# A change to a kernel

A Trainium2 kernel in raw Bass. Each change is traced through the code before it is run; then its result is given, and at the end why.

## The inputs

From the reference program:

~~~python
kernel_name = 'mk_vit_tower_postln_d1_tok_img768_r4_71e3e2'
~~~

The reference program's inputs, by name, type and shape:

~~~text
x: float32 [16, 3, 96, 96]
L0_tok_Wp: float32 [192, 768]
L0_tok_bp: float32 [192]
L0_attn_w_qkv: float32 [192, 2304]
L0_attn_w_out: float32 [768, 192]
L0_attn_b_out: float32 [192]
L0_ffn_Wqk: float32 [192, 384]
L0_ffn_bqk: float32 [384]
L0_ffn_Wv: float32 [3, 192, 64]
L0_ffn_bv: float32 [3, 64]
L0_ffn_conv_w: float32 [64, 1, 3]
L0_ffn_conv_b: float32 [64]
L0_ffn_glob: float32 [4, 64]
L0_ffn_pos_bias: float32 [64, 64]
L0_ffn_Wg1: float32 [192, 32]
L0_ffn_bg1: float32 [32]
L0_ffn_Wg2: float32 [32, 3]
L0_ffn_bg2: float32 [3]
L0_ffn_Wp: float32 [192, 192]
L0_ffn_bp: float32 [192]
~~~

## The kernel

This version passes the check below. Parts that the changes do not touch are left out, as marked.

~~~python
from contextlib import ExitStack
import concourse.bass as bass
from concourse import mybir
F32 = mybir.dt.float32
F32R = mybir.dt.float32r
BF16 = mybir.dt.bfloat16
ALU = mybir.AluOpType
ACT = mybir.ActivationFunctionType
AX = mybir.AxisListType
# ... lines 10 to 16 stand in the diff
PAIRS, HD = 6, 64
SCALE = 0.125
WINDOW_SIDE = 32
NEG = -1.0e30
C_IDENT, C_CAUSAL, C_OUTSIDE, C_EPS, C_MEAN = 0, 128, 164, 165, 166
C_END = C_MEAN + 128
B_TOK, B_OUT, B_FFN, B_QK, B_CONVW, B_CONVB, B_G1 = 0, 2, 4, 6, 10, 13, 14
B_END = 15
F_GATE = 512
F_VAL = F_GATE + 128
F_PROJ = F_VAL + DIM
F_END = F_PROJ + DUP
TOK_PIECES = [slice(0, 1), slice(1, 3), slice(3, 6)]
# ... lines 30 to 56 stand in the diff
    with ExitStack() as ctx:
        def sb(name, shape, dt=F32):
            return ctx.enter_context(nc.sbuf_tensor(name, shape, dt))
        def sem(name):
            return ctx.enter_context(nc.semaphore(name))
# ... lines 62 to 67 left out
        wqk_f = sb("wqk_f", [128, PAIRS, NCH, 256])
# ... lines 69 to 71 left out
        wv_hi = sb("wv_hi", [128, NCH, PATCH], F32R)
        wv_lo = sb("wv_lo", [128, PATCH], F32R)
# ... lines 74 to 77 left out
        ffn_hi = sb("ffn_hi", [128, NCH, F_END], F32R)
        ffn_lo = sb("ffn_lo", [128, F_END], F32R)
        fg2_w = sb("fg2_w", [33, 3])
        bv_all = sb("bv_all", [128, DIM])
        bias = sb("bias", [128, B_END])
        const = sb("const", [128, C_END])
        bfc = sb("bfc", [128, 128 + 2 * TOK], BF16)
        zeros = sb("zeros", [128, 256], BF16)
        posb = sb("posb", [128, TOK])
        posmask = sb("posmask", [128, TOK])
# ... lines 88 to 100 stand in the diff
        qc_t = sb("qc_t", [HD, 2, GT])
        v_t = [sb("v_t", [128, TILES, PATCH])[:],
               x_f[:].rearrange("p g k t -> p (g k t)")[:, 0:TILES * PATCH].rearrange("p (j d) -> p j d", d=PATCH)]
# ... lines 104 to 126 stand in the diff
        proj = [ctx.enter_context(nc.psum_tensor(f"proj{i}", [128, 512], F32)) for i in range(3)]
        score = [ctx.enter_context(nc.psum_tensor(f"score{i}", [128, 512], F32)) for i in range(2)]
        trans = ctx.enter_context(nc.psum_tensor("trans", [128, TILES, 2, SLOT], F32))
        outp = [ctx.enter_context(nc.psum_tensor(f"outp{i}", [128, 512], F32)) for i in range(2)]
        embed_bank = [[proj[0], proj[1]], [score[0], score[1]]]
        ld_const, ld_wv, ld_wo, ld_ffn, ld_small = (sem(s) for s in ("ld_const", "ld_wv", "ld_wo", "ld_ffn", "ld_small"))
        ld_x = [sem(f"ld_x{n}") for n in range(len(X_PIECES))]
        ld_tok = [sem(f"ld_tok{n}") for n in range(len(TOK_PIECES))]
        ld_qk = [sem(f"ld_qk{p}") for p in range(PAIRS // 2)]
        ld_bias = sem("ld_bias")
        st_out, zeros_s = sem("st_out"), sem("zeros_s")
        zeroed = sem("zeroed")
# ... lines 139 to 148 stand in the diff
        attended = sem("attended")
        q_s, k_s = sem("q_s"), sem("k_s")
        v_s = sem("v_s")
# ... lines 152 to 175 stand in the diff
                plan("q", key, (q_s, key + 1))
                plan("k", key, (k_s, key + 1))
            elif kind == "v":
                for half in range(2):
# ... lines 180 to 191 stand in the diff
                n_fv += 1
                plan("fv", key, (fv_s, n_fv))
            elif kind == "lg":
                plan("lg", key, (logit_s, key + 1))
            elif kind == "warm":
# ... lines 197 to 206 stand in the diff
        def _(sp):
            for n, ks in enumerate(TOK_PIECES):
                sp.dma_start(tw_f[:, ks], tok_w[:, ks]).then_inc(ld_tok[n], 16)
                sp.dma_start(x_f[:, 0, ks], x_t[:, 0, ks]).then_inc(ld_x[n], 16)
# ... lines 211 to 214 left out
            for n in range(PAIRS // 2):
                sp.dma_start(wqk_f[:, 2 * n:2 * n + 2], w_qk[:, 2 * n:2 * n + 2]).then_inc(ld_qk[n], 16)
                if n == 0:
                    sp.dma_start(wv_f[:], w_v).then_inc(ld_wv, 16)
                    sp.dma_start(bfc[:], bf_consts).then_inc(ld_const, 16)
                    sp.dma_start(const[:], consts).then_inc(ld_const, 16)
            sp.dma_start(wo_f[:], w_out).then_inc(ld_wo, 16)
            sp.dma_start(ffn_f[:], f_w).then_inc(ld_ffn, 16)
            sp.dma_start(fg2_w[:], f_g2).then_inc(ld_small, 16)
            sp.dma_start(bv_all[:], f_bv).then_inc(ld_small, 16)
# ... lines 225 to 242 stand in the diff
                nc.gpsimd.tensor_tensor(hi[64:128, 1], raw[64:128, 1], hi[64:128, 1].bitcast(F32),
                                        ALU.subtract).then_inc(done, 1)
                pool.wait_ge(done, before + 2)
# ... lines 246 to 251 stand in the diff
            pool.wait_ge(ffn_hi_s, 1)
            lo_part(ffn_lo[:], ffn_hi[:], ffn_f[:], ffn_lo_s, 0)
        @block.scalar
        def _(act):
            act.preload_act_table_set("natural_log_exp_and_others")
            for n, (g, ks) in enumerate(X_PIECES):
# ... lines 258 to 261 left out
                nc.scalar.activation(x_hi[:, g, ks], x_f[:, g, ks], ACT.Copy).then_inc(x_hi_s, 1)
            def raw_hi(n):
                act.wait_ge(ld_qk[n], 16)
                nc.scalar.activation(wqk_hi[:, 2 * n:2 * n + 2], wqk_f[:, 2 * n:2 * n + 2],
# ... lines 266 to 275 stand in the diff
                if n >= QK_RING:
                    act.wait_ge(scored, n - QK_RING + 1)
                for which, (dst, name, done) in enumerate(((q_t, "q", q_s), (k_t, "k", k_s))):
                    act.wait_ge(projected, uses[(name, n)] + 1)
# ... lines 280 to 285 left out
            def exp_scores(n):
# ... lines 287 to 289 left out
                nc.scalar.activation(e_t[:, n % 2], d_t[:, n % 2], ACT.Exp, scale=SCALE).then_inc(exped, 1)
                if ENTRIES[n][0] == "attn":
                    nc.scalar.activation(z_t[:, n], mx_t[:, n, 1], ACT.Exp, scale=-SCALE).then_inc(zeroed_key, 1)
            def copy_transposed(n):
# ... lines 294 to 300 stand in the diff
                dst = o_hi[:, g, p] if kind == "attn" else y_hi[:, g, p]
                nc.scalar.activation(dst, outp[n % 2][:, 0:GT], ACT.Copy).then_inc(o_hi_s, 1)
            def weights_hi(n):
                if n in QK_STEPS:
# ... lines 305 to 311 left out
                else:
                    act.wait_ge(ld_ffn, 16)
                    nc.scalar.activation(ffn_hi[:], ffn_f[:], ACT.Copy).then_inc(ffn_hi_s, 1)
            def copy_values(g, j):
# ... lines 316 to 339 stand in the diff
                    nc.scalar.activation(g1_t[0:32, :, dup, 0:TOK], src, ACT.Relu,
                                         bias=bias[0:32, B_G1:B_G1 + 1]).then_inc(g1_s, 1)
            def gate_exps(g):
                act.wait_ge(gate_d, g + 1)
# ... lines 344 to 346 left out
            for kind, *a in STEPS:
# ... lines 348 to 355 left out
                elif kind == "v":
                    copy_values(*a)
                elif kind == "wts":
# ... lines 359 to 370 stand in the diff
                    gate_exps(*a)
        @block.vector
        def _(dve):
            nc.vector.memset(zeros[:], 0.0).then_inc(zeros_s, 1)
            chain = [0]
            def link(ins):
                chain[0] += 1
                ins.then_inc(dve_chain, 1)
                dve.wait_ge(dve_chain, chain[0])
# ... lines 380 to 387 left out
            def values_lo():
                dve.wait_ge(wv_hi_s, 1)
                nc.vector.tensor_tensor(wv_lo[:], wv_f[:, 0], wv_hi[:, 0].bitcast(F32),
                                        ALU.subtract).then_inc(wv_lo_s, 1)
                nc.vector.tensor_tensor(wv_hi[64:128, 1], wv_f[64:128, 1], wv_hi[64:128, 1].bitcast(F32),
                                        ALU.subtract).then_inc(wv_lo_s, 1)
            def embedding_lo(g):
# ... lines 395 to 411 stand in the diff
                dve.wait_ge(scored, n + 1)
                if kind == "attn":
                    link(nc.vector.tensor_reduce(mx_t[:, n, 0], s, AX.X, ALU.max))
                    link(nc.vector.tensor_scalar(mx_t[:, n, 1], mx_t[:, n, 0], 0.0, None, ALU.max))
# ... lines 416 to 421 left out
            def normalise(n):
# ... lines 423 to 425 left out
                if kind == "attn":
# ... lines 427 to 429 left out
                    link(nc.vector.reciprocal(sm_t[:, n, 2], sm_t[:, n, 1]))
                else:
                    link(nc.vector.reciprocal(sm_t[:, n, 1], sm_t[:, n, 0]))
                    dve.wait_ge(gated, 3 * g + 3)
# ... lines 434 to 447 stand in the diff
                hi, lo = (o_hi[:, g, p], o_lo[:, g, p]) if kind == "attn" else (y_hi[:, g, p], y_lo[:, g, p])
                nc.vector.tensor_tensor(lo, outp[n % 2][:, 0:GT], hi.bitcast(F32), ALU.subtract).then_inc(o_lo_s, 1)
            def convolve(n):
# ... lines 451 to 464 left out
            def gate(g):
# ... lines 466 to 489 left out
                link(nc.vector.tensor_tensor(t[6], t[4], keep, ALU.mult))
                link(nc.vector.tensor_reduce(s[7], t[6], AX.X, ALU.add))
                link(nc.vector.reciprocal(s[0], s[7]))
                link(nc.vector.tensor_tensor(t[7], t[6], wide(s[0]), ALU.mult))
# ... lines 494 to 534 stand in the diff
                elif kind == "s":
                    shift_scores(*a)
                elif kind == "norm":
                    normalise(*a)
                elif kind == "t":
# ... lines 540 to 551 stand in the diff
                    gate(*a)
                elif kind == "h":
                    dve.wait_ge(ld_bias, 16)
# ... lines 555 to 567 stand in the diff
                    ins = nc.tensor.matmul(out, a, b, start=(n == 0), stop=(n == len(ops) - 1))
                return ins
            def take(kind, key):
                n = uses[(kind, key)]
                if n >= 3:
                    pe.wait_ge(*freed_by[n - 3])
                return proj[n % 3]
            def warm(n, count):
                b = take("warm", n)
                for _ in range(count):
                    ins = nc.tensor.matmul(b[:, 0:256], zeros[:, 0:128], zeros[:], start=True, stop=True)
                ins.then_inc(projected, 1)
# ... lines 580 to 585 stand in the diff
                    pe.wait_ge(tok_lo, n + 1)
                for k in range(ks.start, ks.stop):
                    for m in range(NCH):
                        cols = slice(128 * m, 128 * m + 128)
                        for z, (a, b) in enumerate(((tw_hi, x_hi), (tw_hi, x_lo), (tw_lo, x_hi))):
                            ins = nc.tensor.matmul(embed_bank[g][m][:, 0:GT], a[:, k, cols], b[:, g, k],
# ... lines 592 to 595 left out
            def project_qk(n):
                kind, g, p = ENTRIES[n]
                if kind == "attn":
# ... lines 599 to 601 left out
                    w_hi, w_lo = wqk_hi[:, p], wqk_lo[:, p]
                else:
                    pe.wait_ge(h1_lo_s, NCH * g + NCH)
                    pe.wait_ge(ffn_lo_s, 2)
                    w_hi, w_lo = (w[..., 256 * p:256 * p + 256] for w in (ffn_hi, ffn_lo))
# ... lines 607 to 614 stand in the diff
                pe.wait_ge(k_s, n + 1)
                pe.wait_ge(q_s, n + 1)
                if n == 0:
                    pe.wait_ge(h_lo_s, NCH * GROUPS)
# ... lines 619 to 630 left out
                for im in range(GI):
                    cols = slice(TOK * im, TOK * im + TOK)
                    for h in range(2):
                        rows = slice(HD * h, HD * h + HD)
                        q = qc_t[:, 0, cols] if (kind, p, h) == ("ffn", 0, 0) else q_t[rows, n % QK_RING, cols]
                        ins = nc.tensor.matmul(score[n % 2][64 * h:64 * h + TOK, cols], q, k_t[rows, n % QK_RING, cols],
                                               start=False, stop=True, skip_group_check=True)
                ins.then_inc(scored, 1)
# ... lines 639 to 653 stand in the diff
                if kind == "attn":
                    pe.wait_ge(v_s, 2 * TILES * (g + 1))
                else:
                    pe.wait_ge(fv_s, 2 * g + 2)
                val = v_t[g] if kind == "attn" else fv_t[:, TILES * g:TILES * g + TILES]
# ... lines 659 to 715 stand in the diff
                pe.wait_ge(g1_s, 2 * g + 2)
                for im in range(GI):
                    ins = nc.tensor.matmul(b[:, 3 * im:3 * im + 3], g1_t[:, im].rearrange("p d s -> p (d s)"),
                                           fg2_w[:], start=True, stop=True)
                ins.then_inc(projected, 1)
            def expert_values(g, z):
                pe.wait_ge(h1_lo_s, NCH * g + NCH)
# ... lines 723 to 733 stand in the diff
                    project_qk(*a)
                elif kind == "warm":
                    warm(a[0], WARM)
# ... lines 737 to 742 left out
                elif kind == "v":
                    values(*a)
                elif kind == "out":
# ... lines 746 to 753 stand in the diff
                    logits(*a)
                elif kind == "fv":
                    expert_values(*a)
# ... lines 757 to 773 left out
    for col, name in ((B_TOK, "L0_tok_bp"), (B_OUT, "L0_attn_b_out"), (B_FFN, "L0_ffn_bp")):
# ... lines 775 to 814 left out
~~~

## The check

Each version is built for the chip and then run in the instruction-level simulator with its race detector on. The run must end, and the outputs must be finite and agree with the reference within bounds. A version can fail by a data race, a semaphore race, a deadlock, NaN or inf, wrong values, a read of memory that it has not written, or a refusal by the build. The simulator fills memory that was never written with NaN and refuses most reads of bytes that still belong to an earlier tile.

## Change 1, to the kernel above

~~~diff
--- before.py
+++ after.py
@@ -10,7 +10,6 @@
 IMAGES, TOK, SLOT = 16, 36, 64
 GROUPS, GI = 2, 8
 GT = GI * TOK
-TILES = GI // 2
 DIM, NCH = 192, 2
 DUP = 256
 PATCH, PK = 768, 6
@@ -30,27 +29,34 @@
 X_PIECES = [(0, ks) for ks in TOK_PIECES] + [(1, slice(0, 3)), (1, slice(3, 6))]
 QK_STEPS = (0, 2, 3)
 WARM_UP, WARM = 20, 8
+TILE_IMAGES = [(0, 3), (3, 6), (6, 8)]
+TILES = len(TILE_IMAGES)
+ROWS = 3 * TOK
+FV_TILES = [(0, 1), (2,)]
 QK_RING = 3
 ENTRIES = ([("attn", g, p) for g in range(GROUPS) for p in range(PAIRS)]
            + [("ffn", g, p) for g in range(GROUPS) for p in range(2)])
 ENTRY_OF = {e: n for n, e in enumerate(ENTRIES)}
 ORDER = """
 h 0, wts 0, qk 0, h 1, wts 1, qk 1, v 0 0, wts 2
-v 0 1, s 0, norm 0, v 0 2, v 0 3, wts 3, qk 2, s 1
+v 0 1, s 0, norm 0, v 0 2, wts 3, qk 2, s 1
 norm 1, t 0, wts 4, qk 3, s 2, t 1, pv 0, wts 5
-norm 2, qk 4, pv 1, s 3, t 2, norm 3, v 1 0, pv 2
-v 1 1, qk 5, s 4, t 3, v 1 2, v 1 3, norm 4, qk 6
+rows 0, norm 2, qk 4, pv 1, s 3, t 2, norm 3, v 1 0, pv 2
+v 1 1, qk 5, s 4, t 3, v 1 2, norm 4, qk 6
 pv 3, s 5, t 4, norm 5, qk 7, s 6, qk 8, t 5
-norm 6, pv 4, pv 5, s 7, t 6, norm 7, out 0 0, out 0 1
-s 8, pv 6, t 7, qk 9, norm 8, mean 0, qk 10, s 9
-pv 7, t 8, norm 9, warm 0, var 0, pv 8, h1 0, qk 11
-t 9, s 10, norm 10, gate 0, fv 0 0, fv 0 1, lg 0, qk 12
+norm 6, pv 4, pv 5, s 7, t 6, norm 7, out 0 0, st 0 0
+out 0 1, ap 0 0, st 0 1, out 0 2, ap 0 1, st 0 2, s 8, pv 6
+t 7, ap 0 2, qk 9, norm 8, tr 0, h1 0, qk 10, s 9
+pv 7, t 8, norm 9, pv 8, qk 11, gate 0
+t 9, s 10, norm 10, fv 0 0, fv 0 1, lg 0, qk 12
 s 11, t 10, qk 13, norm 11, pv 9, pv 10, t 11, s 12
-norm 12, pv 11, s 13, t 12, out 1 0, norm 13, out 1 1, pv 12
-t 13, mean 1, pv 13, var 1, out2 0 0, out2 0 1, h1 1, mean2 0
-qk 14, gate 1, fv 1 0, fv 1 1, lg 1, qk 15, warm 1, s 14
-s 15, norm 14, var2 0, warm 2, h2 0, t 14, norm 15, pv 14
-t 15, pv 15, out2 1 0, out2 1 1, mean2 1, var2 1, h2 1
+norm 12, pv 11, s 13, t 12, out 1 0, norm 13, st 1 0, out 1 1
+ap 1 0, st 1 1, out 1 2, ap 1 1, st 1 2, ap 1 2, pv 12, t 13
+tr 1, h1 1, pv 13, out2 0 0, st2 0 0, out2 0 1, ap2 0 0, st2 0 1
+qk 14, gate 1, out2 0 2, fv 1 0, fv 1 1, lg 1, ap2 0 1, st2 0 2
+qk 15, s 14, ap2 0 2, tr2 0, s 15, norm 14, fin 0, t 14
+norm 15, pv 14, t 15, pv 15, out2 1 0, st2 1 0, out2 1 1, st2 1 1
+ap2 1 0, out2 1 2, st2 1 2, ap2 1 1, ap2 1 2, tr2 1, fin 1
 """
 STEPS = [(w[0], *map(int, w[1:])) for w in (t.split() for t in ORDER.replace("\n", ",").split(",")) if w]
 def vit_tower(nc, x_t, tok_w, w_qk, w_v, w_out, f_w, f_g2, f_bv, pos_bias, biases, consts, bf_consts, out_t):
@@ -88,13 +94,11 @@
         ident = const[:, C_IDENT:C_IDENT + 128]
         outside = const[:, C_OUTSIDE:C_OUTSIDE + 1]
         eps = const[:, C_EPS:C_EPS + 1]
-        mean_w = const[:, C_MEAN:C_MEAN + 128]
         ident_bf = bfc[:, 0:128]
         band_bf = bfc[:, 128:128 + TOK]
         causal_bf = bfc[:, 128 + TOK:128 + 2 * TOK]
-        h_f = sb("h_f", [128, NCH, GROUPS, GT])
-        h_hi = sb("h_hi", [128, NCH, IMAGES, SLOT], F32R)
-        h_lo = sb("h_lo", [128, NCH, IMAGES, SLOT], F32R)
+        h_hi = sb("h_hi", [128, NCH, IMAGES * TOK], F32R)
+        h_lo = sb("h_lo", [128, NCH, IMAGES * TOK], F32R)
         n_seq = len(ENTRIES)
         q_t = sb("q_t", [128, QK_RING, GT])
         k_t = sb("k_t", [128, QK_RING, GT])
@@ -104,23 +108,32 @@
         fv_t = wv_f[:].rearrange("p c (j d) -> p (c j) d", d=DIM)
         d_t = sb("d_t", [128, 2, GI, TOK])
         e_t = sb("e_t", [128, 2, GI, TOK])
-        p_t = sb("p_t", [128, 2, GI, SLOT])
-        pt_t = sb("pt_t", [128, 2, TILES, 2, 2, TOK])
+        p_t = sb("p_t", [128, 2, GT])
+        pt_t = sb("pt_t", [ROWS, 2, TILES, 2, 3, TOK])
+        image_t = sb("image_t", [ROWS, 3])
         mx_t = sb("mx_t", [128, n_seq, 2, GI])
-        z_t = sb("z_t", [128, n_seq, GI])
         sm_t = sb("sm_t", [128, n_seq, 3, GI])
+        z_t = sm_t[:, :, 2]
         o_hi = x_hi
         o_lo = x_lo
         y_hi, y_lo = (t[:].rearrange("p k d -> p (k d)")[:, 0:GROUPS * 2 * GT].rearrange(
             "p (g c t) -> p g c t", g=GROUPS, c=2) for t in (tw_hi, tw_lo))
-        r_t, c_t, sq_t, ln_t = (
-            wqk_f[:].rearrange("p a c d -> p (a c d)")[:, n * NCH * GT:(n + 1) * NCH * GT].rearrange(
-                "p (c t) -> p c t", c=NCH) for n in range(4))
+        ones_f = sb("ones_f", [128, 128])
+        ones_r = sb("ones_r", [128, ROWS], F32R)
+        ident_r = sb("ident_r", [128, 128], F32R)
+        diag = sb("diag", [128, 2, DIM])
+        rows_r = sb("rows_r", [128, 2, DIM], F32R)
+        ln_st = sb("ln_st", [ROWS, TILES, 6])
+        ln_mv = sb("ln_mv", [ROWS, TILES, 2])
+        ln_ln = sb("ln_ln", [ROWS, TILES, 1])
+        ln_rs = sb("ln_rs", [ROWS, TILES, 1])
         g1_t = sb("g1_t", [33, GI, 2, SLOT])
-        n_ln, n_gm = 4 * NCH * GT, GROUPS * 8 * GI * 3
+        n_ln, n_gm = 0, GROUPS * 8 * GI * 3
         gate_room = wqk_f[:].rearrange("p a c d -> p (a c d)")[:, n_ln:n_ln + n_gm + GROUPS * 8 * GI]
         gm = gate_room[:, 0:n_gm].rearrange("p (g z i e) -> p g z i e", g=GROUPS, z=8, e=3)
         gs = gate_room[:, n_gm:].rearrange("p (g z i) -> p g z i", g=GROUPS, z=8)
+        tok_t = wqk_f[:].rearrange("p a c d -> p (a c d)")[0:ROWS, 1024:1024 + 256 * TILES].rearrange(
+            "p (t d) -> p t d", d=256)
         wgt = sb("wgt", [128, GROUPS, 2, GI])
         out_s = tw_f[:].rearrange("p k d -> p (k d)")[:, 0:GROUPS * NCH * GT].rearrange(
             "p (g c t) -> p g c t", g=GROUPS, c=NCH)
@@ -139,10 +152,11 @@
         tok_hi, tok_lo, x_hi_s, x_lo_s = (sem(s) for s in ("tok_hi", "tok_lo", "x_hi_s", "x_lo_s"))
         qk_hi, qk_lo, wv_hi_s, wv_lo_s, wo_hi_s, wo_lo_s = (
             sem(s) for s in ("qk_hi", "qk_lo", "wv_hi_s", "wv_lo_s", "wo_hi_s", "wo_lo_s"))
-        posmask_s = sem("posmask_s")
+        posmask_s, image_s = sem("posmask_s"), sem("image_s")
         ffn_hi_s, ffn_lo_s, h1_hi_s, h1_lo_s = (sem(s) for s in ("ffn_hi_s", "ffn_lo_s", "h1_hi_s", "h1_lo_s"))
         embedded = sem("embedded")
-        h_hi_s, h_f_s, h_lo_s = (sem(s) for s in ("h_hi_s", "h_f_s", "h_lo_s"))
+        h_hi_s, h_lo_s = sem("h_hi_s"), sem("h_lo_s")
+        diag_s, ident_s, rows_hi_s, rows_s = (sem(s) for s in ("diag_s", "ident_s", "rows_hi_s", "rows_s"))
         projected = sem("projected")
         scored = sem("scored")
         transposed = sem("transposed")
@@ -152,24 +166,20 @@
         shifted, exped, zeroed_key, normed, pt_a, pt_d = (
             sem(s) for s in ("shifted", "exped", "outside_exped", "normed", "pt_a", "pt_d"))
         o_hi_s, o_lo_s = sem("o_hi_s"), sem("o_lo_s")
-        res_s, cen_s, sq_s, rstd_s, h1_s = (sem(s) for s in ("res_s", "cen_s", "sq_s", "rstd_s", "h1_s"))
+        var_s, log_s, rstd_s, tok_s = (sem(s) for s in ("var_s", "log_s", "rstd_s", "tok_s"))
         g1_s, gate_exp, gate_exp2, gated, conv_s, fv_s = (
             sem(s) for s in ("g1_s", "gate_exp", "gate_exp2", "gated", "conv_s", "fv_s"))
         gate_d, gate_g, logit_s = sem("gate_d"), sem("gate_g"), sem("logit_s")
-        outs, scaled = sem("outs"), sem("scaled")
-        dve_chain, act_chain = sem("dve_chain"), sem("act_chain")
+        outs_a, outs_d = sem("outs_a"), sem("outs_d")
+        dve_chain = sem("dve_chain")
         uses, freed_by = {}, []
         def plan(kind, key, freed):
             uses[(kind, key)] = len(freed_by)
             freed_by.append(freed)
-        norms = [(w[0], w[1]) for w in STEPS if w[0] in ("mean", "mean2")]
-        n_of = {}
-        for kind, g in norms:
-            layer = kind[4:]
-            for part in ("out", "mean", "var"):
-                n_of[(part + layer, g)] = norms.index((kind, g))
-            n_of[("h" + (layer or "1"), g)] = norms.index((kind, g))
-        n_res = n_v = n_fv = 0
+        norms = [(w[0], w[1], w[2]) for w in STEPS if w[0] in ("ap", "ap2")]
+        stats = [(w[0], w[1], w[2]) for w in STEPS if w[0] in ("st", "st2")]
+        flips = [(w[0], w[1]) for w in STEPS if w[0] in ("tr", "tr2")]
+        n_v = n_fv = 0
         for w in STEPS:
             kind, key = w[0], w[1:] if len(w) > 2 else w[1]
             if kind == "qk":
@@ -180,12 +190,15 @@
                     n_v += 1
                     plan("v", (*key, half), (v_s, n_v))
             elif kind in ("out", "out2"):
-                n_res += 1
-                plan(kind, key, (res_s, n_res))
-            elif kind in ("mean", "mean2"):
-                plan(kind, key, (cen_s, n_of[(kind, key)] + 1))
-            elif kind in ("var", "var2"):
-                plan(kind, key, (rstd_s, n_of[(kind, key)] + 1))
+                plan(kind, key, (tok_s, norms.index(("ap" + kind[3:], *key)) + 1))
+            elif kind == "tr":
+                for c in range(NCH):
+                    plan(kind, (key, c), (h1_lo_s, NCH * key + c + 1))
+            elif kind == "tr2":
+                plan(kind, (key, 0), (outs_a, key + 1))
+                plan(kind, (key, 1), (outs_d, key + 1))
+            elif kind == "rows":
+                plan(kind, key, (rows_s, 1))
             elif kind == "gate":
                 plan("g1", key, (g1_s, 2 * key + 2))
             elif kind == "fv":
@@ -197,10 +210,17 @@
                 plan("warm", key, (projected, len(freed_by) + 1))
         def bank(kind, key):
             return proj[uses[(kind, key)] % 3]
-        def hcols(t, g, c, rows=128):
-            return t[0:rows, c, GI * g:GI * g + GI, 0:TOK]
+        def hcols(t, g, c):
+            return t[:, c, GT * g:GT * g + GT]
+        def htile(h, c, g, t):
+            first, last = TILE_IMAGES[t]
+            return h[:, c, GT * g + TOK * first:GT * g + TOK * last]
         def by_image(ap):
             return ap.rearrange("p (i t) -> p i t", t=TOK)
+        def tile_rows(t):
+            return TOK * (TILE_IMAGES[t][1] - TILE_IMAGES[t][0])
+        def tile_cols(t):
+            return slice(TOK * TILE_IMAGES[t][0], TOK * TILE_IMAGES[t][1])
         ZEROED = 6
         block = ctx.enter_context(nc.Block())
         @block.sync
@@ -225,18 +245,21 @@
             sp.dma_start(posb[:], pos_bias).then_inc(ld_small, 16)
             for n, g in enumerate((0, 1)):
                 cols = slice(g * GT, (g + 1) * GT)
-                sp.wait_ge(outs, NCH * n + 1)
+                sp.wait_ge(outs_a, n + 1)
                 sp.dma_start(out_t[0:128, cols], out_s[:, g, 0]).then_inc(st_out, 16)
-                sp.wait_ge(outs, NCH * n + 2)
+                sp.wait_ge(outs_d, n + 1)
                 sp.dma_start(out_t[128:DIM, cols], out_s[0:64, g, 1]).then_inc(st_out, 16)
             sp.wait_ge(st_out, 32 * GROUPS)
         @block.gpsimd
         def _(pool):
-            for t in (h_hi, h_lo, p_t, pt_t, g1_t):
-                pool.memset(t[:].bitcast(F32), 0.0).then_inc(zeroed, 1)
-            pool.wait_ge(zeroed, 5)
+            pool.memset(g1_t[:], 0.0).then_inc(zeroed, 1)
+            pool.memset(ones_r[:].bitcast(F32), 0.0).then_inc(zeroed, 1)
+            pool.memset(ones_f[:], 1.0).then_inc(zeroed, 1)
+            pool.wait_ge(zeroed, 3)
             pool.memset(g1_t[32:33], 1.0).then_inc(zeroed, 1)
-            pool.wait_ge(zeroed, 6)
+            pool.memset(ones_r[0:1].bitcast(F32), 1.0).then_inc(zeroed, 1)
+            pool.memset(ones_r[32:33].bitcast(F32), 1.0).then_inc(zeroed, 1)
+            pool.wait_ge(zeroed, ZEROED)
             def lo_part(lo, hi, raw, done, before):
                 nc.gpsimd.tensor_tensor(lo, raw[:, 0], hi[:, 0].bitcast(F32), ALU.subtract).then_inc(done, 1)
                 pool.wait_ge(done, before + 1)
@@ -246,6 +269,13 @@
             for p in range(PAIRS):
                 pool.wait_ge(qk_hi, p // 2 + 1)
                 lo_part(wqk_lo[:, p], wqk_hi[:, p], wqk_f[:, p], qk_lo, 2 * p)
+            pool.wait_ge(ld_const, 32)
+            pool.wait_ge(ld_bias, 16)
+            for layer, col in enumerate((B_OUT, B_FFN)):
+                for c, width in enumerate((128, 64)):
+                    nc.gpsimd.tensor_tensor(diag[:, layer, 128 * c:128 * c + width], ident[:, 0:width],
+                                            bias[:, col + c:col + c + 1].broadcast_to([128, width]),
+                                            ALU.mult).then_inc(diag_s, 1)
             pool.wait_ge(wo_hi_s, 1)
             nc.gpsimd.tensor_tensor(wo_lo[:], wo_f[:], wo_hi[:].bitcast(F32), ALU.subtract).then_inc(wo_lo_s, 1)
             pool.wait_ge(wo_lo_s, 1)
@@ -266,10 +296,9 @@
                                      ACT.Copy).then_inc(qk_hi, 1)
             def embedding_hi(g):
                 act.wait_ge(ld_bias, 16)
-                act.wait_ge(zeroed, ZEROED)
                 for m in range(NCH):
                     act.wait_ge(embedded, NCH * g + m + 1)
-                    nc.scalar.activation(hcols(h_hi, g, m), by_image(embed_bank[g][m][:, 0:GT]), ACT.Identity,
+                    nc.scalar.activation(hcols(h_hi, g, m), embed_bank[g][m][:, 0:GT], ACT.Identity,
                                          bias=bias[:, B_TOK + m:B_TOK + m + 1]).then_inc(h_hi_s, 1)
             def copy_q_k(n):
                 kind, g, p = ENTRIES[n]
@@ -294,7 +323,11 @@
                 act.wait_ge(transposed, n + 1)
                 if n >= 2:
                     act.wait_ge(attended, n - 1)
-                nc.scalar.activation(pt_t[0:64, n % 2, :, :, 0], trans[0:64, :, :, 0:TOK], ACT.Copy).then_inc(pt_a, 1)
+                if n == 0:
+                    act.wait_ge(image_s, 1)
+                for i, tiles in ((0, TILES), (2, 2)):
+                    nc.scalar.activation(pt_t[:, n % 2, 0:tiles, :, i], trans[0:ROWS, 0:tiles, :, 0:TOK], ACT.Copy,
+                                         scale=image_t[:, i:i + 1]).then_inc(pt_a, 1)
             def copy_outputs(n):
                 kind, g, p = ENTRIES[n]
                 act.wait_ge(attended, n + 1)
@@ -316,24 +349,34 @@
                 for half in range(2):
                     u = (g, j, half)
                     act.wait_ge(projected, uses[("v", u)] + 1)
-                    nc.scalar.activation(v_t[g][:, j, 384 * half:384 * half + 384], bank("v", u)[:, 0:384],
+                    rows = tile_rows(j)
+                    nc.scalar.activation(v_t[g][0:rows, j, 384 * half:384 * half + 384], bank("v", u)[0:rows, 0:384],
                                          ACT.Copy).then_inc(v_s, 1)
-            def square(kind, g):
-                act.wait_ge(cen_s, n_of[(kind, g)] + 1)
-                nc.scalar.activation(sq_t, c_t, ACT.Square).then_inc(sq_s, 1)
-            def inverse_deviation(kind, g):
-                n = n_of[(kind, g)]
-                act.wait_ge(projected, uses[(kind, g)] + 1)
-                nc.scalar.activation(ln_t[:, 0], bank(kind, g)[:, 0:GT], ACT.Ln, bias=eps).then_inc(act_chain, 1)
-                act.wait_ge(act_chain, n + 1)
-                nc.scalar.activation(ln_t[:, 1], ln_t[:, 0], ACT.Exp, scale=-0.5).then_inc(rstd_s, 1)
+            def bias_rows(n):
+                act.wait_ge(ld_const, 32)
+                nc.scalar.activation(ident_r[:], ident, ACT.Copy).then_inc(ident_s, 1)
+                act.wait_ge(projected, uses[("rows", n)] + 1)
+                nc.scalar.activation(rows_r[:], bank("rows", n)[:, 0:2 * DIM].rearrange("p (l d) -> p l d", d=DIM),
+                                     ACT.Copy).then_inc(rows_hi_s, 1)
+            def inverse_deviation(kind, g, t):
+                n = stats.index((kind, g, t))
+                rows = tile_rows(t)
+                act.wait_ge(var_s, n + 1)
+                nc.scalar.activation(ln_ln[0:rows, t], ln_mv[0:rows, t, 1:2], ACT.Ln, bias=eps[0:rows]).then_inc(log_s, 1)
+                act.wait_ge(log_s, n + 1)
+                nc.scalar.activation(ln_rs[0:rows, t], ln_ln[0:rows, t], ACT.Exp, scale=-0.5).then_inc(rstd_s, 1)
             def split_h1(g):
-                for m in range(NCH):
-                    act.wait_ge(h1_s, NCH * g + m + 1)
-                    nc.scalar.activation(hcols(h_hi, g, m), by_image(h_f[:, m, g]), ACT.Copy).then_inc(h1_hi_s, 1)
+                for c in range(NCH):
+                    act.wait_ge(projected, uses[("tr", (g, c))] + 1)
+                    nc.scalar.activation(hcols(h_hi, g, c), bank("tr", (g, c))[:, 0:GT],
+                                         ACT.Copy).then_inc(h1_hi_s, 1)
+            def copy_result(g):
+                act.wait_ge(projected, uses[("tr2", (g, 0))] + 1)
+                nc.scalar.activation(out_s[:, g, 0], bank("tr2", (g, 0))[:, 0:GT], ACT.Copy).then_inc(outs_a, 1)
             def gate_hidden(g):
                 act.wait_ge(projected, uses[("g1", g)] + 1)
                 src = by_image(bank("g1", g)[0:32, 0:GT])
+                act.wait_ge(zeroed, ZEROED)
                 if g:
                     act.wait_ge(logit_s, g)
                 for dup in range(2):
@@ -359,12 +402,14 @@
                     weights_hi(*a)
                 elif kind == "h":
                     embedding_hi(*a)
-                elif kind in ("mean", "mean2"):
-                    square(kind, *a)
-                elif kind in ("var", "var2"):
+                elif kind == "rows":
+                    bias_rows(*a)
+                elif kind in ("st", "st2"):
                     inverse_deviation(kind, *a)
                 elif kind == "h1":
                     split_h1(*a)
+                elif kind == "fin":
+                    copy_result(*a)
                 elif kind == "gate":
                     gate_hidden(*a)
                 elif kind == "lg":
@@ -395,17 +440,20 @@
                 for m in range(NCH):
                     n = NCH * g + m
                     dve.wait_ge(h_hi_s, n + 1)
-                    nc.vector.tensor_scalar(h_f[:, m, g], embed_bank[g][m][:, 0:GT],
-                                            bias[:, B_TOK + m:B_TOK + m + 1], None, ALU.add).then_inc(h_f_s, 1)
-                    dve.wait_ge(h_f_s, n + 1)
-                    nc.vector.tensor_tensor(hcols(h_lo, g, m), by_image(h_f[:, m, g]),
-                                            hcols(h_hi, g, m).bitcast(F32), ALU.subtract).then_inc(h_lo_s, 1)
+                    nc.vector.scalar_tensor_tensor(
+                        out=hcols(h_lo, g, m), in0=embed_bank[g][m][:, 0:GT],
+                        scalar=bias[:, B_TOK + m:B_TOK + m + 1], in1=hcols(h_hi, g, m).bitcast(F32),
+                        op0=ALU.add, op1=ALU.subtract).then_inc(h_lo_s, 1)
             def position_mask():
                 dve.wait_ge(ld_small, 16 * 3)
                 dve.wait_ge(ld_const, 32)
                 nc.vector.scalar_tensor_tensor(out=posmask[:], in0=posb[:], scalar=1.0 / SCALE,
                                                in1=const[:, C_CAUSAL:C_CAUSAL + TOK], op0=ALU.mult,
                                                op1=ALU.add).then_inc(posmask_s, 1)
+            def image_columns():
+                dve.wait_ge(ld_const, 32)
+                nc.vector.tensor_reduce(image_t[:], ident[0:ROWS, 0:ROWS].rearrange("p (i t) -> p i t", t=TOK), AX.X,
+                                        ALU.add).then_inc(image_s, 1)
             def shift_scores(n):
                 kind, g, p = ENTRIES[n]
                 s = by_image(score[n % 2][:, 0:GT])
@@ -434,14 +482,15 @@
                     link(nc.vector.tensor_tensor(sm_t[:, n, 2], sm_t[:, n, 1], wgt[:, g, p], ALU.mult))
                 if n >= 2:
                     dve.wait_ge(transposed, n - 1)
-                nc.vector.tensor_tensor(p_t[:, n % 2, :, 0:TOK], e_t[:, n % 2],
+                nc.vector.tensor_tensor(by_image(p_t[:, n % 2]), e_t[:, n % 2],
                                         sm_t[:, n, 2].unsqueeze(2).broadcast_to([128, GI, TOK]),
                                         ALU.mult).then_inc(normed, 1)
             def copy_transposed(n):
                 dve.wait_ge(transposed, n + 1)
                 if n >= 2:
                     dve.wait_ge(attended, n - 1)
-                nc.vector.tensor_copy(pt_t[64:128, n % 2, :, :, 1], trans[64:128, :, :, 0:TOK]).then_inc(pt_d, 1)
+                nc.vector.tensor_scalar(pt_t[:, n % 2, :, :, 1], trans[0:ROWS, :, :, 0:TOK], image_t[:, 1:2], None,
+                                        ALU.mult).then_inc(pt_d, 1)
             def outputs_lo(n):
                 kind, g, p = ENTRIES[n]
                 dve.wait_ge(o_hi_s, n + 1)
@@ -494,41 +543,48 @@
                 nc.vector.tensor_copy(wgt[0:64, g, 0], t[7][0:64, :, 0]).then_inc(gated, 1)
                 nc.vector.tensor_copy(wgt[64:128, g, 0], t[7][64:128, :, 1]).then_inc(gated, 1)
                 nc.vector.tensor_copy(wgt[:, g, 1], t[7][:, :, 2]).then_inc(gated, 1)
-            def residual(kind, g, m):
-                n = n_of[(kind, g)]
-                if n:
-                    dve.wait_ge(cen_s, n)
-                dve.wait_ge(projected, uses[(kind, (g, m))] + 1)
-                col = (B_OUT if kind == "out" else B_FFN) + m
-                nc.vector.scalar_tensor_tensor(out=r_t[:, m], in0=bank(kind, (g, m))[:, 0:GT],
-                                               scalar=bias[:, col:col + 1], in1=h_f[:, m, g], op0=ALU.add,
-                                               op1=ALU.add).then_inc(res_s, 1)
-            def centre(kind, g):
-                n = n_of[(kind, g)]
-                dve.wait_ge(projected, uses[(kind, g)] + 1)
-                if n:
-                    dve.wait_ge(sq_s, n)
-                    dve.wait_ge(scaled, NCH * n)
-                nc.vector.tensor_tensor(c_t, r_t, bank(kind, g)[:, 0:GT].unsqueeze(1).broadcast_to([128, NCH, GT]),
-                                        ALU.subtract).then_inc(cen_s, 1)
-            def scale(kind, g):
-                n = n_of[(kind, g)]
+            def bias_rows_lo(n):
+                dve.wait_ge(rows_hi_s, 1)
+                nc.vector.tensor_tensor(rows_r[32:64], bank("rows", n)[32:64, 0:2 * DIM].rearrange("p (l d) -> p l d", d=DIM),
+                                        rows_r[32:64].bitcast(F32), ALU.subtract).then_inc(rows_s, 1)
+            def statistics(kind, g, t):
+                n = stats.index((kind, g, t))
+                rows = tile_rows(t)
+                which = "out" + kind[2:]
+                dve.wait_ge(projected, uses[(which, (g, t))] + 1)
+                link(nc.vector.bn_stats(ln_st[0:rows, t], bank(which, (g, t))[0:rows, 0:DIM]))
+                if n >= TILES:
+                    dve.wait_ge(log_s, n - TILES + 1)
+                nc.vector.bn_aggr(ln_mv[0:rows, t], ln_st[0:rows, t]).then_inc(var_s, 1)
+            def normalise_tokens(kind, g, t):
+                n = stats.index(("st" + kind[2:], g, t))
+                rows = tile_rows(t)
+                which = "out" + kind[2:]
+                turn = flips.index(("tr" + kind[2:], g))
                 dve.wait_ge(rstd_s, n + 1)
-                for m in range(NCH):
-                    dst = h_f[:, m, g] if kind == "h1" else out_s[:, g, m]
-                    nc.vector.tensor_tensor(dst, c_t[:, m], ln_t[:, 1], ALU.mult).then_inc(
-                        h1_s if kind == "h1" else outs, 1)
-                    dve.sem_inc(scaled, 1)
-                if kind == "h1":
-                    for m in range(NCH):
-                        dve.wait_ge(h1_hi_s, NCH * g + m + 1)
-                        nc.vector.tensor_tensor(hcols(h_lo, g, m), by_image(h_f[:, m, g]),
-                                                hcols(h_hi, g, m).bitcast(F32), ALU.subtract).then_inc(h1_lo_s, 1)
+                if turn:
+                    before, g0 = flips[turn - 1]
+                    dve.wait_ge(projected, uses[(before, (g0, 1))] + 1)
+                src = bank(which, (g, t))[0:rows, 0:DIM]
+                mean, rstd = ln_mv[0:rows, t, 0:1], ln_rs[0:rows, t]
+                nc.vector.tensor_scalar(tok_t[0:rows, t, 0:DIM], src, mean, rstd, ALU.subtract, ALU.mult)
+                nc.vector.tensor_scalar(tok_t[0:rows, t, DIM:256], src[:, 128:DIM], mean, rstd, ALU.subtract,
+                                        ALU.mult).then_inc(tok_s, 1)
+            def split_h1_lo(g):
+                for c in range(NCH):
+                    dve.wait_ge(h1_hi_s, NCH * g + c + 1)
+                    nc.vector.tensor_tensor(hcols(h_lo, g, c), bank("tr", (g, c))[:, 0:GT],
+                                            hcols(h_hi, g, c).bitcast(F32), ALU.subtract).then_inc(h1_lo_s, 1)
+            def copy_result(g):
+                dve.wait_ge(projected, uses[("tr2", (g, 1))] + 1)
+                nc.vector.tensor_copy(out_s[0:64, g, 1], bank("tr2", (g, 1))[0:64, 0:GT]).then_inc(outs_d, 1)
             def expert_values(g, z):
                 dve.wait_ge(projected, uses[("fv", (g, z))] + 1)
-                src = bank("fv", (g, z))[:, 0:2 * DIM].rearrange("p (j d) -> p j d", d=DIM)
-                nc.vector.tensor_tensor(fv_t[:, TILES * g + 2 * z:TILES * g + 2 * z + 2], src,
-                                        bv_all[:].unsqueeze(1).broadcast_to([128, 2, DIM]), ALU.add).then_inc(fv_s, 1)
+                first, count, rows = FV_TILES[z][0], len(FV_TILES[z]), tile_rows(FV_TILES[z][0])
+                src = bank("fv", (g, z))[0:rows, 0:count * DIM].rearrange("p (j d) -> p j d", d=DIM)
+                nc.vector.tensor_tensor(fv_t[0:rows, TILES * g + first:TILES * g + first + count], src,
+                                        bv_all[0:rows].unsqueeze(1).broadcast_to([rows, count, DIM]),
+                                        ALU.add).then_inc(fv_s, 1)
             for kind, *a in STEPS:
                 if kind == "qk" and ENTRIES[a[0]][0::2] == ("ffn", 0):
                     convolve(*a)
@@ -540,12 +596,16 @@
                     copy_transposed(*a)
                 elif kind == "pv":
                     outputs_lo(*a)
-                elif kind in ("out", "out2"):
-                    residual(kind, *a)
-                elif kind in ("mean", "mean2"):
-                    centre(kind, *a)
-                elif kind in ("h1", "h2"):
-                    scale(kind, *a)
+                elif kind == "rows":
+                    bias_rows_lo(*a)
+                elif kind in ("st", "st2"):
+                    statistics(kind, *a)
+                elif kind in ("ap", "ap2"):
+                    normalise_tokens(kind, *a)
+                elif kind == "h1":
+                    split_h1_lo(*a)
+                elif kind == "fin":
+                    copy_result(*a)
                 elif kind == "fv":
                     expert_values(*a)
                 elif kind == "lg":
@@ -555,13 +615,15 @@
                     embedding_lo(*a)
                 elif kind == "wts" and a[0] == 1:
                     values_lo()
+                elif kind == "wts" and a[0] == 2:
+                    image_columns()
                 elif kind == "wts" and a[0] == 5:
                     position_mask()
         @block.tensor
         def _(pe):
             def features(out, w_hi, w_lo, h, tokens_first=False):
-                ops = [(w_hi[:, 0], h(h_hi, 0, 128)), (w_hi[:, 0], h(h_lo, 0, 128)), (w_lo, h(h_hi, 0, 128)),
-                       (w_hi[:, 1], h(h_hi, 1, 128)), (w_hi[0:64, 1], h(h_lo, 1, 64))]
+                ops = [(w_hi[:, 0], h(h_hi, 0)), (w_hi[:, 0], h(h_lo, 0)), (w_lo, h(h_hi, 0)),
+                       (w_hi[:, 1], h(h_hi, 1)), (w_hi[:, 1], h(h_lo, 1))]
                 for n, (a, b) in enumerate(ops):
                     if tokens_first:
                         a, b = b, a
@@ -580,6 +642,8 @@
             pe.wait_ge(zeros_s, 1)
             for _ in range(WARM_UP):
                 nc.tensor.matmul(outp[0][:, 0:256], zeros[:, 0:128], zeros[:], start=True, stop=True)
+            nc.tensor.matmul(trans[:, 2].rearrange("p h s -> p (h s)"), zeros[:, 0:128], zeros[:, 0:128], start=True,
+                             stop=True)
             for n, (g, ks) in enumerate(X_PIECES):
                 pe.wait_ge(x_lo_s, n + 1)
                 if g == 0:
@@ -607,8 +671,8 @@
                 for which, name in enumerate("qk"):
                     b = take(name, n)
                     cols = slice(128 * which, 128 * which + 128)
-                    features(by_image(b[:, 0:GT]), w_hi[:, :, cols], w_lo[:, cols],
-                             lambda t, c, rows: hcols(t, g, c, rows)).then_inc(projected, 1)
+                    features(b[:, 0:GT], w_hi[:, :, cols], w_lo[:, cols],
+                             lambda h, c: hcols(h, g, c)).then_inc(projected, 1)
             def scores(n):
                 kind, g, p = ENTRIES[n]
                 out = by_image(score[n % 2][:, 0:GT])
@@ -639,15 +703,15 @@
             def transposes(n):
                 pe.wait_ge(normed, n + 1)
                 if n >= 1:
-                    pe.wait_ge(pt_a, n)
+                    pe.wait_ge(pt_a, 2 * n)
                     pe.wait_ge(pt_d, n)
                 for j in range(TILES):
-                    src = p_t[:, n % 2, 2 * j:2 * j + 2, :].rearrange("p i s -> p (i s)")
-                    ins = nc.tensor.transpose(trans[:, j].rearrange("p h s -> p (h s)"), src, ident)
+                    ins = nc.tensor.transpose(trans[0:tile_rows(j), j].rearrange("p h s -> p (h s)"),
+                                              p_t[:, n % 2, tile_cols(j)], ident)
                 ins.then_inc(transposed, 1)
             def outputs(n):
                 kind, g, p = ENTRIES[n]
-                pe.wait_ge(pt_a, n + 1)
+                pe.wait_ge(pt_a, 2 * n + 2)
                 pe.wait_ge(pt_d, n + 1)
                 if n >= 2:
                     pe.wait_ge(o_lo_s, n - 1)
@@ -659,57 +723,72 @@
                 for j in range(TILES):
                     for h in range(2):
                         d = HD * (2 * p + h) if (kind, p) != ("ffn", 1) else 2 * HD
-                        ins = nc.tensor.matmul(outp[n % 2][HD * h:HD * h + HD, 2 * TOK * j:2 * TOK * (j + 1)],
-                                               val[:, j, d:d + HD], pt_t[:, n % 2, j, h].rearrange("p i t -> p (i t)"),
-                                               start=True, stop=True)
+                        rows = tile_rows(j)
+                        probs = pt_t[0:rows, n % 2, j, h].rearrange("p i t -> p (i t)")[:, 0:rows]
+                        ins = nc.tensor.matmul(outp[n % 2][HD * h:HD * h + HD, tile_cols(j)],
+                                               val[0:rows, j, d:d + HD], probs, start=True, stop=True)
                 ins.then_inc(attended, 1)
             def values(g, j):
                 pe.wait_ge(wv_lo_s, 2)
                 for half in range(2):
                     b = take("v", (g, j, half))
-                    im, cols = GI * g + 2 * j, slice(384 * half, 384 * half + 384)
-                    features(b[:, 0:384], wv_hi[:, :, cols], wv_lo[:, cols],
-                             lambda t, c, rows: t[0:rows, c, im:im + 2, :].rearrange("p i s -> p (i s)"),
-                             tokens_first=True).then_inc(projected, 1)
-            def project_out(g, m):
+                    cols = slice(384 * half, 384 * half + 384)
+                    features(b[0:tile_rows(j), 0:384], wv_hi[:, :, cols], wv_lo[:, cols],
+                             lambda h, c: htile(h, c, g, j), tokens_first=True).then_inc(projected, 1)
+            def bias_rows(n):
+                b = take("rows", n)
+                pe.wait_ge(diag_s, 4)
+                nc.tensor.matmul(b[:, 0:2 * DIM], ones_f[:], diag[:].rearrange("p l d -> p (l d)"), start=True,
+                                 stop=True).then_inc(projected, 1)
+            def residual(b, g, t, layer):
+                rows = tile_rows(t)
+                nc.tensor.matmul(b[0:rows, 0:DIM], ones_r[:, 0:rows], rows_r[:, layer], start=True, stop=False,
+                                 skip_group_check=True)
+                for c, width in enumerate((128, 64)):
+                    for part in (h_hi, h_lo):
+                        nc.tensor.matmul(b[0:rows, 128 * c:128 * c + width], htile(part, c, g, t), ident_r[:, 0:width],
+                                         start=False, stop=False, skip_group_check=True)
+            def project_out(g, t):
                 pe.wait_ge(wo_lo_s, 1)
-                b = take("out", (g, m))
-                cols = slice(128 * m, 128 * m + 128)
+                pe.wait_ge(rows_s, 1)
+                b = take("out", (g, t))
+                rows, cols = tile_rows(t), tile_cols(t)
+                residual(b, g, t, 0)
                 for p in range(PAIRS):
                     pe.wait_ge(o_lo_s, ENTRY_OF[("attn", g, p)] + 1)
                     for z, (w, o) in enumerate(((wo_hi, o_hi), (wo_hi, o_lo), (wo_lo, o_hi))):
-                        ins = nc.tensor.matmul(b[:, 0:GT], w[:, p, cols], o[:, g, p],
-                                               start=(p == 0 and z == 0), stop=(p == PAIRS - 1 and z == 2))
+                        ins = nc.tensor.matmul(b[0:rows, 0:DIM], o[:, g, p, cols], w[:, p, 0:DIM], start=False,
+                                               stop=(p == PAIRS - 1 and z == 2), skip_group_check=True)
                 ins.then_inc(projected, 1)
-            def project_experts(g, m):
+            def project_experts(g, t):
+                b = take("out2", (g, t))
+                rows, cols = tile_rows(t), tile_cols(t)
+                residual(b, g, t, 1)
                 pe.wait_ge(o_lo_s, ENTRY_OF[("ffn", g, 1)] + 1)
-                b = take("out2", (g, m))
-                cols = slice(F_PROJ + 128 * m, F_PROJ + 128 * m + 128)
-                ops = [(ffn_hi[:, 0, cols], y_hi[:, g, 0]), (ffn_hi[:, 0, cols], y_lo[:, g, 0]),
-                       (ffn_lo[:, cols], y_hi[:, g, 0]), (ffn_hi[:, 1, cols], y_hi[:, g, 1]),
-                       (ffn_hi[0:64, 1, cols], y_lo[0:64, g, 1])]
+                w = slice(F_PROJ, F_PROJ + DIM)
+                ops = [(ffn_hi[:, 0, w], y_hi[:, g, 0, cols]), (ffn_hi[:, 0, w], y_lo[:, g, 0, cols]),
+                       (ffn_lo[:, w], y_hi[:, g, 0, cols]), (ffn_hi[:, 1, w], y_hi[:, g, 1, cols]),
+                       (ffn_hi[:, 1, w], y_lo[:, g, 1, cols])]
                 for z, (w, y) in enumerate(ops):
-                    ins = nc.tensor.matmul(b[:, 0:GT], w, y, start=(z == 0), stop=(z == 4))
+                    ins = nc.tensor.matmul(b[0:rows, 0:DIM], y, w, start=False, stop=(z == 4), skip_group_check=True)
                 ins.then_inc(projected, 1)
-            def statistic(kind, g):
-                n = n_of[(kind, g)]
-                if kind.startswith("mean"):
-                    pe.wait_ge(res_s, 2 * n + 2)
-                    src = r_t
-                else:
-                    pe.wait_ge(sq_s, n + 1)
-                    src = sq_t
-                b = take(kind, g)
-                nc.tensor.matmul(b[:, 0:GT], mean_w, src[:, 0], start=True, stop=False)
-                nc.tensor.matmul(b[:, 0:GT], mean_w[0:64], src[0:64, 1], start=False, stop=True
-                                 ).then_inc(projected, 1)
+            def to_features(kind, g):
+                b = [take(kind, (g, c)) for c in range(NCH)]
+                for t in range(TILES):
+                    rows, cols = tile_rows(t), tile_cols(t)
+                    pe.wait_ge(tok_s, norms.index(("ap" + kind[2:], g, t)) + 1)
+                    for c in range(NCH):
+                        ins = nc.tensor.transpose(b[c][:, cols], tok_t[0:rows, t, 128 * c:128 * c + 128],
+                                                  ident[0:rows, 0:rows])
+                        if t == TILES - 1:
+                            ins.then_inc(projected, 1)
             def gate_hidden(g):
                 pe.wait_ge(h1_lo_s, NCH * g + NCH)
                 pe.wait_ge(ffn_lo_s, 2)
                 b = take("g1", g)
                 cols = slice(F_GATE, F_GATE + 128)
-                features(by_image(b[:, 0:GT]), ffn_hi[:, :, cols], ffn_lo[:, cols],
-                         lambda t, c, rows: hcols(t, g, c, rows)).then_inc(projected, 1)
+                features(b[:, 0:GT], ffn_hi[:, :, cols], ffn_lo[:, cols],
+                         lambda h, c: hcols(h, g, c)).then_inc(projected, 1)
             def logits(g):
                 b = take("lg", g)
                 pe.wait_ge(ld_small, 16 * 3)
@@ -723,11 +802,9 @@
                 pe.wait_ge(ffn_lo_s, 2)
                 b = take("fv", (g, z))
                 cols = slice(F_VAL, F_VAL + DIM)
-                for jj in range(2):
-                    im = GI * g + 4 * z + 2 * jj
-                    ins = features(b[:, DIM * jj:DIM * jj + DIM], ffn_hi[:, :, cols], ffn_lo[:, cols],
-                                   lambda t, c, rows: t[0:rows, c, im:im + 2, :].rearrange("p i s -> p (i s)"),
-                                   tokens_first=True)
+                for n, j in enumerate(FV_TILES[z]):
+                    ins = features(b[0:tile_rows(j), DIM * n:DIM * n + DIM], ffn_hi[:, :, cols], ffn_lo[:, cols],
+                                   lambda h, c: htile(h, c, g, j), tokens_first=True)
                 ins.then_inc(projected, 1)
             for kind, *a in STEPS:
                 if kind == "qk":
@@ -746,8 +823,10 @@
                     project_out(*a)
                 elif kind == "out2":
                     project_experts(*a)
-                elif kind in ("mean", "mean2", "var", "var2"):
-                    statistic(kind, *a)
+                elif kind in ("tr", "tr2"):
+                    to_features(kind, *a)
+                elif kind == "rows":
+                    bias_rows(*a)
                 elif kind == "gate":
                     gate_hidden(*a)
                 elif kind == "lg":
~~~

### Trace

1. Hunks in order.
- Constants: three token tiles, `TILE_IMAGES = [(0, 3), (3, 6), (6, 8)]`, of 108, 108 and 72 rows; `FV_TILES`; a new `ORDER`.
- Buffers: `h_f`, `r_t`, `c_t`, `sq_t`, `ln_t` go. `image_t`, `ones_f`, `ones_r`, `ident_r`, `diag`, `rows_r` and `ln_*` come. `z_t` aliases `sm_t`, `tok_t` aliases `wqk_f`, and `trans` shrinks.
- Semaphores and plan: `out`/`out2` banks are freed by `tok_s`, `tr` by `h1_lo_s`, `tr2` by `outs_a`/`outs_d`, `rows` by `rows_s`.
- SP: stores wait on `outs_a` and `outs_d`.
- Pool: six memsets, plus `diag`.
- ACT: `pt_t` copies scaled by `image_t`, `bias_rows`, Ln/Exp per tile, `split_h1`, `copy_result`.
- DVE: `h_lo` in one instruction, `image_columns`, `bn_stats`/`bn_aggr`, `normalise_tokens`, `split_h1_lo`, experts by tile.
- PE: five-op features with all 128 rows, a zero matmul into `trans[:, 2]`, transposes by tile, residual through the PE, `to_features`.

2. Pool memsets. Three increments, `wait_ge(zeroed, 3)`, then three more give 6, equal to `ZEROED`. The row writes of 1.0 follow the zero fills through that wait. PE reads `ones_f` after `diag_s` 4, which Pool reaches only after `wait_ge(zeroed, ZEROED)`. Closed.

3. Probability layout. `p_t` columns are image*36+key, and the transpose puts them on rows 0:108. `image_t` sums blocks of `ident[0:108, 0:108]`, so it is the image indicator. `pt_t[:, ..., i]` is therefore block diagonal. ACT writes i=0 for three tiles and i=2 for two, DVE writes i=1 for three. Tile 2 uses `[:, 0:rows]` = 72 columns, only i=0 and 1. Rows 72:108 of `trans` tile 2 are read but were written by the zero matmul. `pt_a` goes up by two per entry, matching `2 * n` and `2 * n + 2`. `image_t` on DVE is followed by linked instructions in `s 0` before `t 0`. Values and counts close.

4. Do ACT and DVE now meet in the `trans` bank? Both read `trans[0:ROWS]` after `transposed >= n + 1`, and nothing orders the two reads. Before, ACT had rows 0:64 and DVE rows 64:128. The Trainium skill, page "PSUM — Partial Sum Buffer", states that ScalarE and VectorE reads in one bank and quadrant collide, reads against reads included. On hardware this is a real hazard. Whether the simulator's detector counts two reads is not shown, so it stays a possible B.

5. `trans` now takes 3*128*4 = 1536 bytes, less than a bank. Where `outp[0]` then starts depends on the PSUM allocator, which is not shown; no verdict rests on it.

6. Bias rows. `diag` times all-ones gives the bias in every partition. `rows_r` holds hi in row 0 and lo in row 32 after DVE's subtraction, and `ones_r` picks those two. `ident_r` is copied on ACT before the rows copy, whose semaphore leads to `rows_s`, which PE awaits. Closed.

7. Aliases. `tok_t` takes columns 1024:1792 of `wqk_f`, which are pairs 2 and 3. Their reads end before `qk 3` can project, long before `ap 0 0`. The gate room is 384 + 128 = 512 columns, so it is disjoint. `z_t` sits in `sm_t[:, n, 2]`, overwritten by the reciprocal; the line reading it is left out, but the printed reciprocal reads slot 1. No fault shown.

8. LayerNorm tile buffers. `st 1 0` follows `ap 0 2`, `st2 0 0` follows `ap 1 2`, `st2 1 0` follows `ap2 0 2`, and in each `st` step the linked `bn_stats` with its wait stands before `bn_aggr` raises `var_s`, which ACT awaits, so `ln_rs` and `ln_mv` are not overwritten early. `tok_t` reuse waits on `projected` of the previous flip's c=1. Closed.

9. The proj ring. `take` waits on `freed_by[n - 3]`. First use of out banks: `out 0 0`, `out 0 1`, `out 0 2`, then `qk 9`. q9 waits for `ap 0 0` and k9 for `ap 0 1`, both ahead of it in `ORDER`. `tr 0` waits for `ap 0 2`, also ahead. Closed. The `out 1` group has all three `ap` steps before `tr 1`. Closed.

10. The late group, counted. Uses before `out2 0 0`: qk 0 to 13 give 28, v gives 12, rows 1, out 6, tr 4, gate 1, fv 2, lg 1, total 55. So `out2 0 0` is use 55, `out2 0 1` 56, q14 57, k14 58, `g1 1` 59, `out2 0 2` 60, `fv 1 0` 61, `fv 1 1` 62, `lg 1` 63.
- k14 waits `freed_by[55]`, `tok_s >= 7`, from `ap2 0 0`, which is ahead. Good.
- `gate 1` on PE calls `take("g1", 1)`, n = 59, and waits `freed_by[56]`. The plan line `(tok_s, norms.index(("ap" + kind[3:], *key)) + 1)` gives ("ap2", 0, 1), index 7, so `tok_s >= 8`.

11. Who brings `tok_s` to 8? Only DVE in step `ap2 0 1`. `ORDER` reads `qk 14, gate 1, out2 0 2, fv 1 0, fv 1 1, lg 1, ap2 0 1, st2 0 2`. DVE walks the same `STEPS`. Before `ap2 0 1` it meets `fv 1 0`, where `dve.wait_ge(projected, uses[("fv", (g, z))] + 1)` asks for `projected >= 62`. PE stands at `gate 1` with uses 0 to 58 done, so `projected` is 59.

12. Can anything else break the cycle? `projected` is raised by PE only, and the PE queue is held at the `tok_s` wait. The second instruction of `normalise_tokens` is the only increment of `tok_s`, and it sits behind `fv 1 0` in DVE's stream. ACT, Pool and SP raise neither. The left-out parts of `convolve` and the DVE gate lie elsewhere and cannot move `ap2 0 1` ahead of `fv 1 0`. PE waits on DVE and DVE waits on PE for ever.

13. The rest. `out2 1 1` and `out2 1 2` would have closed on `outs_a`/`outs_d`. The five-op features only add a lo*lo term on rows 64:128. `fv_t` uses 6 of 8 slots.

14. Weighing. The cycle at `gate 1` / `fv 1 0` holds on every schedule. The read-against-read meeting in `trans` comes earlier in time but counts only if the detector reports two reads. The forecast is a deadlock between PE's wait `tok_s >= 8` and DVE's wait `projected >= 62`.

Verdict before the run: it deadlocks (chance of passing: 3 in 100).

### Result

The version failed with a data race.

~~~text
PsumBankConflict: PSUM bank conflict (core 0): DVE READ(trans) and the earlier Activation READ(trans) both use PSUM bank 5, partitions 0-31, and nothing orders them: the earlier instruction is Activation instruction #34 and engine DVE is only synchronized with Activation instructions through #32.
Prior Instruction I-205 : ACT Activation out=[dt.float32@pt_t_set+72:[[1296, 108], [108, 4], [1, 36]]] in=[dt.float32@trans_set:[[384, 108], [64, 4], [1, 36]], 0, dt.float32@image_t_set+2:[[3, 108], [1, 1]], 0] func=ActivationFunctionType.Copy  update:S[pt_a]++1
Current Instruction I-576 : DVE TensorScalarPtr wait:S[transposed]>=1 out=[dt.float32@pt_t_set+36:[[1296, 108], [108, 6], [1, 36]]] in=[dt.float32@trans_set:[[384, 108], [64, 6], [1, 36]], dt.float32@image_t_set+1:[[3, 108], [1, 1]]] op0=AluOpType.mult reverse0=False op1=AluOpType.bypass reverse1=False apply_transpose=False is_tensor_scalar_addr=False is_scalar_tensor_tensor=False is_tensor_tensor_scan=False negate_second_output=False  update:S[pt_d]++1
~~~

## Trying a fix

Step 4 found it: DVE I-576 (wait `transposed` >= 1) and Activation I-205 (#34, the two-tile copy) both read `trans`, bank 5; DVE knows Activation only through #32. DVE must wait for `pt_a` `2 * n + 2`. Steps 10 to 12's cycle is mended too, with its twin at `lg 1`.

~~~diff
--- before.py
+++ after.py
@@ -54,6 +54,6 @@
 ap 1 0, st 1 1, out 1 2, ap 1 1, st 1 2, ap 1 2, pv 12, t 13
 tr 1, h1 1, pv 13, out2 0 0, st2 0 0, out2 0 1, ap2 0 0, st2 0 1
-qk 14, gate 1, out2 0 2, fv 1 0, fv 1 1, lg 1, ap2 0 1, st2 0 2
-qk 15, s 14, ap2 0 2, tr2 0, s 15, norm 14, fin 0, t 14
+qk 14, ap2 0 1, gate 1, out2 0 2, st2 0 2, fv 1 0, fv 1 1, ap2 0 2, lg 1
+qk 15, s 14, tr2 0, s 15, norm 14, fin 0, t 14
 norm 15, pv 14, t 15, pv 15, out2 1 0, st2 1 0, out2 1 1, st2 1 1
 ap2 1 0, out2 1 2, st2 1 2, ap2 1 1, ap2 1 2, tr2 1, fin 1
@@ -488,4 +488,5 @@
             def copy_transposed(n):
                 dve.wait_ge(transposed, n + 1)
+                dve.wait_ge(pt_a, 2 * n + 2)
                 if n >= 2:
                     dve.wait_ge(attended, n - 1)
~~~

Both ACT copies of entry n finish before DVE reads `trans`; PE still waits for both engines before it overwrites the bank. In the ring, `gate 1` (use 59) needs `tok_s` 8 and `lg 1` (use 63) needs `tok_s` 9; both `ap2` steps now stand ahead, after their statistics. Use indices and norm indices stay unchanged. The remaining risk is a fault in the alias of `sm_t` or in left-out lines, which the first message hid. Chance of passing: 71 in 100.

The patched version passed the check.

The run confirms the two patches together in the simulator, not on a chip. The wait on `pt_a` cures the fault: it orders both ACT reads before DVE's read. It gives up the overlap of the copies of one entry and makes DVE's own waits on `transposed` and `attended` there redundant. The `ORDER` hunk answers a cycle that no run reached, so its need rests on the count. Every tile and both copying engines stay.

## Why change 1 failed

The deciding rule goes by bank and 32-partition quadrant, and it covers two reads. The PSUM page of the Trainium skill states it, and the check applies it.

The kernel before the change let both engines read at once too, but ACT had rows 0:64 and DVE rows 64:128, so no quadrant was shared.

On a chip, overlapping ScalarE and VectorE reads of this kind end with status 1004 and mostly wrong data, as the same page reports.

The trace in hindsight. Step 4 found the pair and cited the rule, then left it open whether the detector counts two reads. The missing order was already certain from the code. Step 14 set it behind the deadlock, although the pair stands at `t 0`, far ahead of `gate 1`.

The count in steps 10 to 12 holds. The cycle was never met in a run, since the race ended the first one and the patched version moves the steps. The trace checked no wait past use 59 in that group and so missed a second cycle: `lg 1`, use 63, waits for `tok_s >= 9`, which `ap2 0 2` supplies. That step stood behind `s 14` in DVE's stream, whose printed wait asks for `scored >= 15`, and PE raises `scored` to 15 only in its own `s 14`, behind `lg 1`.

To carry over. When a change alters what any two of TensorE, ScalarE and VectorE access in one PSUM bank, check that accesses by different engines which share a 32-partition quadrant are ordered, reads against reads included. Weigh such an unordered pair by how early it is met, ahead of a later deadlock. After finding one cycle in a ring of banks, count on to the end of the ring's uses.
